# A change to a kernel

A Trainium2 kernel in Tile for eight cores. Each change is traced through the code before it is run; then its result is given, and at the end why.

## The inputs

From the reference program:

~~~python
kernel_name = 'mk_decoder_preln_d1_seqx_r4_af1ab0'
~~~

The reference program's inputs, by name, type and shape, before any split over the cores:

~~~text
x: bfloat16 [2, 512, 1024]
ctx_4096: bfloat16 [2, 1024, 1024]
L0_attn_w_qkv: bfloat16 [1536, 1024]
L0_attn_b_qkv: bfloat16 [1536]
L0_attn_w_o: bfloat16 [1024, 1024]
L0_attn_b_o: bfloat16 [1024]
L0_xattn_x1_scale: bfloat16 [1]
L0_xattn_x1_zp: bfloat16 [1]
L0_xattn_x2_scale: bfloat16 [1]
L0_xattn_x2_zp: bfloat16 [1]
L0_ffn_W_org: bfloat16 [1024, 1024]
L0_ffn_lora_down: bfloat16 [8, 1024, 64]
L0_ffn_lora_up: bfloat16 [8, 64, 1024]
L0_ffn_lora_keys: bfloat16 [8, 128]
L0_ffn_Wq: bfloat16 [128, 1024]
~~~

## The kernel

This version passes the check below. Parts that the changes do not touch are left out, as marked.

~~~python
import numpy as np
import ml_dtypes
from concourse import mybir
import concourse.bass as bass
from concourse.libnrt import PhysicalAddress, logical_to_physical_core_id
DT = mybir.dt.bfloat16
F32 = mybir.dt.float32
ACT = mybir.ActivationFunctionType
ALU = mybir.AluOpType
AX = mybir.AxisListType
EPS = 1e-5
BIG = 1e30
SAFE = 75.0
U8 = mybir.dt.uint8
def input_shard_spec():
    every = ("core_a", "core_b", "hbm")
    return {
        "x": ("core_a", None, None),
        "ctx_4096": ("core_a", ("core_b", "hbm"), None),
        "L0_attn_w_o": (every, None),
        "L0_ffn_W_org": (every, None),
    }
def _consts():
    ident = np.eye(128)
    rot = np.zeros((128, 128))
# ... lines 26 to 53 stand in the diff
        cp = st.enter_context(tc.sbuf_pool(name="consts", bufs=1))
        wk = st.enter_context(tc.sbuf_pool(name="work", bufs=2))
        ps = st.enter_context(tc.psum_pool(name="ps", bufs=1))
        def sb(shape, dt, name):
            return cp.tile(shape, dt, name=name)
        def big(shape, dt, name):
            return ps.tile(shape, dt, name=name, tag="st", bufs=2)
# ... lines 61 to 67 stand in the diff
        brow = sb([1, 384], DT, "brow")
        wsl = [sb([128, 1024], DT, f"wsl{i}") for i in range(2)]
        ctxr = sb([128, 2, 1024], DT, "ctxr")
        cmine = sb([128, 2, 1024], DT, "cmine")
        cq = sb([128, 8, 1024], DT, "cq")
        down = sb([128, 8, 512], DT, "down")
        up = sb([128, 4, 1024], DT, "up")
        wqk = sb([128, 1024], DT, "wqk")
        keys = sb([8, 128], DT, "keys")
        bo = sb([1, 1024], DT, "bo")
        qs = sb([128, 4], DT, "qs")
        wall = [sb([128, 8, 1024], DT, f"wall{i}") for i in range(2)]
        oall = sb([128, 4, 2, 128], DT, "oall")
        sall = sb([1, 4, 8], F32, "sall")
        gath = [sb([128, 8, 256], DT, f"gath{i}") for i in range(4)]
        st.enter_context(tc.manual_schedule(engines={mybir.EngineType.PE, mybir.EngineType.Pool, mybir.EngineType.SP}))
        vt = sb([128, 4, 2, 33], DT, "vt")
        warm_in = sb([128, 512], DT, "warm_in")
        nc.vector.memset(warm_in[:], 0.0)
        st1 = sb([128, 4, 128], DT, "st1")
        nc.gpsimd.memset(st1[:], 0.0)
        unit = sb([128, 64], DT, "unit")
        nc.gpsimd.memset(unit[:], 0.0)
# ... lines 91 to 96 stand in the diff
        nc.scalar.preload_act_table_set("natural_log_exp_and_others")
        nc.sync.dma_start(out=ident[:], in_=ident_d[:])
        def load_x(i):
            nc.sync.dma_start(out=xt[i][:], in_=x[128 * i:128 * i + 128, :])
        load_x(0)
        load_x(1)
        pid = nc.sync.partition_id()
        g4 = nc.sync.snap(pid % 4)
        nc.sync.dma_start(out=wq[0][:], in_=wqkv[bass.ds(g4 * 256, 128), :])
# ... lines 106 to 118 stand in the diff
        for k, n in enumerate(["x1_scale", "x1_zp", "x2_scale", "x2_zp"]):
# ... lines 120 to 132 stand in the diff
        ones_f = sb([1, 128], F32, "ones_f")
        nc.vector.memset(ones_f[:], 1.0)
        epsb = sb([128, 1], F32, "epsb")
        nc.vector.memset(epsb[:], EPS)
        def warm(n):
            t = acc([128, 512], F32, "warm")
            for _ in range(n):
                nc.tensor.matmul(t[:], warm_in[:, 0:128], warm_in[:], start=True, stop=True)
        def evac(k, out_, in_):
            if k % 2:
                nc.vector.tensor_copy(out_, in_)
            else:
                nc.scalar.copy(out_, in_)
        def transpose8(dst, src, k):
            t = big([128, 8, 128], DT, "tp")
            for c in range(8):
                nc.tensor.transpose(t[:, c, :], src[:, 128 * c:128 * c + 128], ident[:])
            evac(k, dst, t[:])
        def ln_stats(halves, lnscale=None):
            s = wk.tile([128, 2, 6], F32, name="bns", tag="bns")
            for h in range(2):
                nc.vector.bn_stats(s[:, h, :], halves[h])
            mv = wk.tile([128, 2], F32, name="mv", tag="mv")
            nc.vector.bn_aggr(mv[:], s[:].rearrange("p a b -> p (a b)"))
            r = wk.tile([128, 1], F32, name="rstd", tag="rstd")
            nc.scalar.activation(r[:], mv[:, 1:2], ACT.Ln, bias=epsb[:])
            if lnscale is None:
                nc.scalar.activation(r[:], r[:], ACT.Exp, scale=-0.5)
            else:
                nc.scalar.activation(r[:], r[:], ACT.Exp, scale=-0.5, bias=lnscale)
            return mv, r
        with tc.collective(replica_groups=[list(range(8))],
                           shared_outs=[wall[0][:], wall[1][:], oall[:], sall[:], cq[:]] + [t[:] for t in gath], sems=9) as cc:
            def fan(sends_of, waits_of, also=None):
                for arm in tc.SwitchCoreId([mybir.EngineType.Pool], n=128):
                    me = arm.logical % 8
                    base = arm.logical - me
                    for group in sends_of(me):
                        tr = []
                        for sem, dst, src, peer, engines in group:
                            pa = PhysicalAddress.from_phys(logical_to_physical_core_id(base + peer, arm.node_id_4), node_id=arm.node_id_4)
                            tr.append(bass.RemoteDMATransfer(
                                dma_engine_mask=engines, srcs=[bass.Src(src)],
                                dsts=[bass.Dst(dst, rid=pa.rid, pnc=pa.pnc, write_sem=sem.sem)]))
                        cc.remote_dma_fused(tr)
                    if also:
                        also()
# ... lines 180 to 186 stand in the diff
            ln1 = sb([128, 4], F32, "ln1")
            rs1 = sb([128, 4], F32, "rs1")
            rs1h = sb([128, 4], F32, "rs1h")
            stT = sb([128, 512], DT, "stT")
            def stats1(i):
                t = wk.tile([128, 2, 6], F32, name="bns", tag="bns")
                for h in range(2):
                    nc.vector.bn_stats(t[:, h, :], xt[i][:, 512 * h:512 * h + 512])
                nc.vector.bn_aggr(mv1[:, i, :], t[:].rearrange("p a b -> p (a b)"))
            def rows1(h):
                two = slice(2 * h, 2 * h + 2)
                nc.scalar.activation(ln1[:, two], mv1[:, two, 1], ACT.Ln, bias=epsb[:])
                nc.scalar.activation(rs1[:, two], ln1[:, two], ACT.Exp, scale=-0.5)
                nc.scalar.activation(st1[:, two, 1], ln1[:, two], ACT.Exp, scale=0.5)
                nc.vector.tensor_scalar(st1[:, two, 0:128:32], mv1[:, two, 0:1].to_broadcast([128, 2, 4]), -1.0, None, ALU.mult)
                nc.vector.tensor_copy(st1[:, two, 2], rs1[:, two])
                nc.vector.tensor_copy(rs1h[:, two], st1[:, two, 2])
                nc.vector.tensor_tensor(st1[:, two, 3], rs1[:, two], rs1h[:, two], ALU.subtract)
            def rows1T(h):
                t = acc([128, 2, 128], DT, "stp")
                for k in range(2):
                    nc.tensor.transpose(t[:, k, :], st1[:, 2 * h + k, :], ident[:])
                nc.scalar.copy(stT[:, 256 * h:256 * h + 256], t[:].rearrange("p a b -> p (a b)"))
# ... lines 210 to 241 stand in the diff
                nc.tensor.matmul(wsp[32 * a:32 * a + 32, :], unit[:, 0:32], wT[:, c, :], start=(c < 4), stop=(c > 4))
            nc.tensor.matmul(wsp[0:32, :], unit[0:1, 32:64], brow[:], start=False, stop=True)
# ... lines 244 to 260 stand in the diff
            nc.vector.reciprocal(inv[:], qf[:, 0:4:2])
            lninv = sb([128, 1], F32, "lninv")
            nc.scalar.activation(lninv[:], inv[:, 0:1], ACT.Ln)
            s12 = sb([128, 1], F32, "s12")
            nc.vector.tensor_tensor(s12[:], qf[:, 0:1], qf[:, 2:3], ALU.mult)
# ... lines 266 to 374 stand in the diff
                    n = 128 * (i + 1)
                    op = acc([128, 256], F32, "op")
                    l = wk.tile([128, 8], F32, name="l", tag="l")
                    for h in range(8):
# ... lines 379 to 386 stand in the diff
                        nc.vector.tensor_scalar(nm_[:], mx[:], -scale, None, ALU.mult)
                        p = wk.tile([128, 512], DT, name="p", tag="p")
                        nc.scalar.activation(p[:, :n], s[:, :n], ACT.Exp, bias=nm_[:], scale=scale, accum_out=l[:, h:h + 1])
                        pt = acc([128, 512], DT, "pt")
                        for j in range(i + 1):
                            nc.tensor.transpose(pt[:, 128 * j:128 * j + 128], p[:, 128 * j:128 * j + 128], ident[:])
                        pb = wk.tile([128, 512], DT, name="pb", tag="pb")
                        nc.vector.tensor_copy(pb[:, :n], pt[:, :n])
                        for j in range(i + 1):
                            nc.tensor.matmul(op[:, 32 * h:32 * h + 32], pb[:, 128 * j:128 * j + 128],
                                             vt[:, j, h // 4, 0:32], start=(j == 0), stop=(j == i))
                    rl8 = wk.tile([128, 8], F32, name="rl8", tag="rl8")
                    nc.vector.reciprocal(rl8[:], l[:])
                    o = wk.tile([128, 256], DT, name="o", tag="o")
                    nc.vector.tensor_tensor(o[:].rearrange("p (h d) -> p h d", h=8), op[:].rearrange("p (h d) -> p h d", h=8),
                                            rl8[:].unsqueeze(2).to_broadcast([128, 8, 32]), ALU.mult)
                    ot = acc([128, 2, 128], DT, "ot")
                    for c in range(2):
                        nc.tensor.transpose(ot[:, c, :], o[:, 128 * c:128 * c + 128], ident[:])
                    nc.vector.tensor_copy(oT[:, i, :, :], ot[:])
            fan(lambda me: [[(cc.sems[3], oall[:, me % 4, :, :], oT[:, peer % 4, :, :], peer, quarter[k]) for k, peer in enumerate(batch(me))]],
                lambda me: [(cc.sems[3], 16, oall[:])])
            nc.gpsimd.memset(down[:, :, 0:1], 0.0)
            nc.gpsimd.memset(up[:, :, 0:1], 0.0)
            for a in range(8):
                nc.sync.dma_start(out=down[:, a, :].rearrange("p (e r) -> p e r", e=8),
                                  in_=ins["L0_ffn_lora_down"][:, 128 * a:128 * a + 128, :].rearrange("e p r -> p e r"))
# ... lines 414 to 420 stand in the diff
                for k in range(n):
                    w = 1024 // n
                    nc.tensor.matmul(dst[k][:], ident_f[:], keep[:, w * k:w * k + w], start=True, stop=False)
                return dst
            r_ = [acc([128, 512], F32, f"r{h}") for h in range(2)]
            for h in range(2):
                cols = slice(512 * h, 512 * h + 512)
                nc.tensor.matmul(r_[h][:], ident[:], xown[:, cols], start=True, stop=False)
                nc.tensor.matmul(r_[h][:], ones_b[0:1, :], bo[:, cols], start=False, stop=False)
            for h in range(2):
                for c in range(8):
                    nc.tensor.matmul(r_[h][:], oall[:, c // 2, c % 2, :], wall[0][:, 4 * h:4 * h + 4, 128 * c:128 * c + 128], start=False, stop=(c == 7))
            r2 = reseed(r_, "x1", 2)
            mv, qa = ln_stats([r_[0][:], r_[1][:]], lnscale=lninv[:])
            qb = sb([128, 1], F32, "qb")
            nc.vector.tensor_scalar(qb[:], mv[:, 0:1], qa[:], qf[:, 1:2], ALU.mult, ALU.subtract)
            nc.vector.tensor_scalar(qb[:], qb[:], -1.0, None, ALU.mult)
            kp = big([128, 8], DT, "kp")
            nc.tensor.transpose(kp[:], keys[:], ident[0:8, 0:8])
            keysT = sb([128, 8], DT, "keysT")
            nc.vector.tensor_copy(keysT[:], kp[:])
            gp = big([128, 8, 8], F32, "gp")
            for c in range(8):
                nc.tensor.matmul(gp[:, c, :], wqk[:, 128 * c:128 * c + 128], keysT[:], start=True, stop=True)
            gt = sb([128, 8, 8], DT, "gt")
            nc.vector.tensor_scalar(gt[:], gp[:], 1.0 / (512.0 * np.sqrt(128.0)), None, ALU.mult)
            qu = sb([128, 1024], U8, "qu")
            q1 = sb([128, 1024], DT, "q1")
            q1T = sb([128, 8, 128], DT, "q1T")
            nc.scalar.activation(qu[:, 0:512], r_[0][:], ACT.Identity, bias=qb[:], scale=qa[:])
            nc.vector.tensor_scalar(qu[:, 512:1024], r_[1][:], qa[:], qb[:], ALU.mult, ALU.add)
            for h in range(2):
                cols = slice(512 * h, 512 * h + 512)
                nc.vector.tensor_scalar(q1[:, cols], qu[:, cols], qf[:, 1:2], s12[:], ALU.subtract, ALU.mult)
                t = big([128, 4, 128], DT, "tq")
                for c in range(4):
                    nc.tensor.transpose(t[:, c, :], q1[:, 512 * h + 128 * c:512 * h + 128 * c + 128], ident[:])
                evac(h, q1T[:, 4 * h:4 * h + 4, :], t[:])
            for h in range(2):
                for c in range(8):
                    nc.tensor.matmul(r2[h][:], q1T[:, c, :], cq[:, c, 512 * h:512 * h + 512], start=False, stop=(c == 7))
            r3 = reseed(r2, "x2", 4)
            mv, r = ln_stats([r2[0][:], r2[1][:]])
            nb = sb([128, 1], F32, "nb")
            nc.vector.tensor_scalar(nb[:], mv[:, 0:1], r[:], -1.0, ALU.mult, ALU.mult)
            y3 = sb([128, 1024], DT, "y3")
            y3T = sb([128, 8, 128], DT, "y3T")
            nc.scalar.activation(y3[:, 0:512], r2[0][:], ACT.Identity, bias=nb[:], scale=r[:])
            nc.vector.tensor_scalar(y3[:, 512:1024], r2[1][:], r[:], nb[:], ALU.mult, ALU.add)
            ty = [acc([128, 4, 128], DT, "ty") for h in range(2)]
            for h in range(2):
                for c in range(4):
                    nc.tensor.transpose(ty[h][:, c, :], y3[:, 512 * h + 128 * c:512 * h + 128 * c + 128], ident[:])
                evac(h, y3T[:, 4 * h:4 * h + 4, :], ty[h][:])
            yp = acc([128, 8], F32, "yp")
            for c in range(8):
                nc.tensor.matmul(yp[:, c:c + 1], y3[:, 128 * c:128 * c + 128], ones_b[:, 0:1], start=True, stop=True)
            ysum = sb([128, 8], DT, "ysum")
            nc.vector.tensor_copy(ysum[:], yp[:])
            hp = acc([128, 4, 128], F32, "hp")
            def lora(e):
                for c in range(8):
                    nc.tensor.matmul(hp[:, e, :], down[:, c, 128 * e:128 * e + 128], y3T[:, c, :], start=(c == 0), stop=(c == 7))
            lora(0)
            sp = acc([1, 8], F32, "sp")
            for c in range(8):
                nc.tensor.matmul(sp[:], ysum[:, c:c + 1], gt[:, c, :], start=(c == 0), stop=(c == 7))
            smine = sb([1, 8], F32, "smine")
            nc.vector.tensor_copy(smine[:], sp[:])
            for e in range(1, 4):
                lora(e)
            fan(lambda me: [[(cc.sems[4], sall[:, me % 4, :], smine[:], peer, 1 << k) for k, peer in enumerate(batch(me))]],
                lambda me: [(cc.sems[4], 4, sall[:])])
            def base(k):
                for c in range(8):
                    nc.tensor.matmul(r3[k][:], y3T[:, c, :], wall[1][:, 2 * k:2 * k + 2, 128 * c:128 * c + 128], start=False, stop=False)
            base(0)
            base(1)
            sc = sb([1, 8], F32, "sc8")
            nc.vector.tensor_reduce(sc[:], sall[:].rearrange("p r e -> p e r"), AX.X, ALU.add)
            smx = sb([1, 1], F32, "smx")
            nc.vector.tensor_reduce(smx[:], sc[:], AX.X, ALU.max)
            nc.vector.tensor_scalar(smx[:], smx[:], -1.0, None, ALU.mult)
            se = sb([1, 8], F32, "se")
            sl = sb([1, 1], F32, "sl")
            nc.scalar.activation(se[:], sc[:], ACT.Exp, bias=smx[:], accum_out=sl[:])
            nc.vector.reciprocal(sl[:], sl[:])
            nc.vector.tensor_scalar(se[:], se[:], sl[:], None, ALU.mult)
            cb = acc([128, 8], F32, "cb")
# ... lines 510 to 514 left out
            nc.vector.tensor_tensor(hT[:], hp[:], cv[:].unsqueeze(2).to_broadcast([128, 4, 128]), ALU.mult)
            res = [sb([128, 256], DT, f"res{k}") for k in range(4)]
            for k in range(4):
                if k > 1:
                    base(k)
                for e in range(4):
                    nc.tensor.matmul(r3[k][:], hT[:, e, :], up[:, e, 256 * k:256 * k + 256], start=False, stop=(e == 3))
                evac(k, res[k][:], r3[k][:])
# ... lines 523 to 528 left out
~~~

## The check

Each version is built for the chip and then run in the instruction-level simulator with its race detector on. The run must end, and the outputs must be finite and agree with the reference within bounds. A version can fail by a data race, a semaphore race, a deadlock, NaN or inf, wrong values, a read of memory that it has not written, or a refusal by the build. The simulator fills memory that was never written with NaN and refuses most reads of bytes that still belong to an earlier tile. Tile gives a tile its slot at its first write; tiles of one tag take their slots in the order in which the code first writes them, while other ready work may be reordered; a deadlock over slots is found when the kernel is built. The race detector takes semaphore waits and drains, with what follows from them, as order. Queue order serves between TensorE's matmuls and transposes, except in the row-tile case below; on another engine it does not order a compute instruction's write after an earlier compute instruction's read, whatever the distance. It also counts as data races, when nothing orders them, two engines on one PSUM bank and 32-partition quadrant, reads included; two matmuls from different row tiles of one tiling mode into one bank and quadrant; and two Pool instructions in which different Q7 cores both read or both write the same 16 partitions, the cores being counted from each operand's start partition. A wait on an engine's compute instruction covers its earlier compute instructions. Most reads of SBUF or PSUM bytes last written under another tensor's name are refused, padding included.

## Change 1, to the kernel above

~~~diff
--- before.py
+++ after.py
@@ -26,28 +26,28 @@
     for j in range(64):
         rot[2 * j + 1, 2 * j] = -1.0
         rot[2 * j, 2 * j + 1] = 1.0
-    krep = np.zeros((128, 4, 128))
+    krep = np.zeros((128, 2, 128))
     for h in range(2):
+        sl = slice(32 * h, 32 * h + 32)
         for a in range(4):
-            sl = slice(32 * h, 32 * h + 32)
-            so = slice(32 * a, 32 * a + 32)
-            krep[sl, 2 * h, so] = ident[sl, sl]
-            krep[sl, 2 * h + 1, so] = rot[sl, sl]
+            krep[sl, 0, 32 * a:32 * a + 32] = ident[sl, sl]
+            krep[sl, 1, 32 * a:32 * a + 32] = rot[sl, sl]
     mask = np.where(np.arange(128)[None, :] <= np.arange(128)[:, None], 0.0, -BIG)
     inv = 1.0 / 10000.0 ** (np.arange(0, 32, 2) / 32.0)
     ang = np.arange(512)[None, :] * inv[:, None]
-    cos = np.repeat(np.cos(ang), 2, axis=0)
-    sin = np.repeat(np.sin(ang), 2, axis=0)
-    late = np.concatenate([rot, krep.reshape(128, 512), mask, np.tile(cos, (4, 1)), np.tile(sin, (4, 1))], axis=1)
-    return ident.astype(ml_dtypes.bfloat16), late.astype(ml_dtypes.bfloat16)
+    cos = np.tile(np.repeat(np.cos(ang), 2, axis=0), (4, 1))
+    sin = np.tile(np.repeat(np.sin(ang), 2, axis=0), (4, 1))
+    late = np.concatenate([rot, krep.reshape(128, 256), cos, sin], axis=1)
+    return [a.astype(ml_dtypes.bfloat16) for a in (ident, late, mask)]
 def kernel(tc, ins, outs):
     nc = tc.nc
     x, ctx = ins["x"][0], ins["ctx_4096"][0]
     wqkv, bqkv = ins["L0_attn_w_qkv"], ins["L0_attn_b_qkv"]
     out = outs[0].rearrange("b s d -> (b s) d")
-    ident_np, late_np = _consts()
+    ident_np, late_np, mask_np = _consts()
     ident_d = nc.inline_tensor(ident_np, name="ident_tab")
     late_d = nc.inline_tensor(late_np, name="late_tab")
+    mask_d = nc.inline_tensor(mask_np, name="mask_tab")
     scale = 1.0 / np.sqrt(32.0)
     import contextlib
     with contextlib.ExitStack() as st:
@@ -61,7 +61,8 @@
         def acc(shape, dt, name):
             return ps.tile(shape, dt, name=name, tag="acc", bufs=4)
         ident = sb([128, 128], DT, "ident")
-        late = sb([128, 128 + 512 + 128 + 1024], DT, "late")
+        late = sb([128, 128 + 256 + 1024], DT, "late")
+        mask = sb([128, 128], DT, "mask")
         xt = [sb([128, 1024], DT, f"xt{i}") for i in range(4)]
         xown = sb([128, 1024], DT, "xown")
         wq = [sb([128, 1024], DT, f"wq{i}") for i in range(3)]
@@ -91,6 +92,9 @@
         nc.gpsimd.memset(unit[:, 0:1], 1.0)
         nc.gpsimd.memset(unit[:, 33:34], 1.0)
         nc.gpsimd.memset(vt[:], 1.0)
+        keep = sb([128, 128], DT, "keep")
+        nc.gpsimd.memset(keep[:], 1.0)
+        nc.gpsimd.affine_select(keep[:], keep[:], pattern=[[1, 128]], compare_op=ALU.is_ge, fill=0.0, base=0, channel_multiplier=-1)
         parts = sb([4, 128], DT, "parts")
         nc.gpsimd.memset(parts[:], 1.0)
         nc.gpsimd.affine_select(parts[:], parts[:], pattern=[[0, 128]], compare_op=ALU.is_ge, fill=0.0, base=-2, channel_multiplier=1)
@@ -106,13 +110,13 @@
         nc.sync.dma_start(out=wq[2][0:64, :], in_=wqkv[bass.ds(g4 * 64 + 1024, 64), :])
         nc.sync.dma_start(out=wq[2][64:128, :], in_=wqkv[bass.ds(g4 * 64 + 1280, 64), :])
         nc.sync.dma_start(out=wq[1][:], in_=wqkv[bass.ds(g4 * 256 + 128, 128), :])
-        load_x(2)
-        load_x(3)
         b1 = bqkv[:].unsqueeze(0)
         nc.sync.dma_start(out=brow[:, 0:256], in_=b1[:, bass.ds(g4 * 256, 256)])
         nc.sync.dma_start(out=brow[:, 256:320], in_=b1[:, bass.ds(g4 * 64 + 1024, 64)])
         nc.sync.dma_start(out=brow[:, 320:384], in_=b1[:, bass.ds(g4 * 64 + 1280, 64)])
         nc.sync.dma_start(out=late[:], in_=late_d[:])
+        load_x(2)
+        load_x(3)
         nc.sync.dma_start(out=ctxr[:], in_=ctx.rearrange("(a p) d -> p a d", p=128))
         nc.sync.dma_start(out=wsl[0][:], in_=ins["L0_attn_w_o"][:, :])
         nc.sync.dma_start(out=wsl[1][:], in_=ins["L0_ffn_W_org"][:, :])
@@ -120,13 +124,13 @@
             nc.scalar.dma_start(out=qs[:, k:k + 1], in_=ins["L0_xattn_" + n][:].unsqueeze(0).to_broadcast([128, 1]))
         nc.sync.dma_start(out=xown[:], in_=x[bass.ds(g4 * 128, 128), :])
         nc.sync.dma_start(out=bo[:], in_=ins["L0_attn_b_o"][:].unsqueeze(0))
+        nc.sync.dma_start(out=mask[:], in_=mask_d[:])
         nc.sync.dma_start(out=keys[:], in_=ins["L0_ffn_lora_keys"][:, :])
         nc.sync.dma_start(out=wqk[:], in_=ins["L0_ffn_Wq"][:, :])
         rot = late[:, 0:128]
-        krep = late[:, 128:640].rearrange("p (k m) -> p k m", k=4)
-        mask = late[:, 640:768]
-        cos = late[:, 768:1280]
-        sin = late[:, 1280:1792]
+        krep = late[:, 128:384].rearrange("p (k m) -> p k m", k=2)
+        cos = late[:, 384:896]
+        sin = late[:, 896:1408]
         ones_b = sb([128, 128], DT, "ones_b")
         nc.vector.memset(ones_b[:], 1.0)
         ident_f = sb([128, 128], F32, "ident_f")
@@ -180,7 +184,7 @@
                     for sem, n, buf in waits_of(me):
                         cc.wait_inc(sem, n, acquire=[buf])
             batch = lambda me: [4 * (me // 4) + k for k in range(4)]
-            xT = sb([128, 8, 512], DT, "xT")
+            xT = [sb([128, 8, 256], DT, f"xT{h}") for h in range(2)]
             wT = sb([128, 8, 384], DT, "wT")
             ws = [sb([128, 8, 128], DT, f"ws{k}") for k in range(2)]
             mv1 = sb([128, 4, 2], F32, "mv1")
@@ -210,32 +214,103 @@
             def share(k):
                 inc = cc.remote_dma_broadcast_einops(wall[k][:], ws[k][:].rearrange("p a b -> p (a b)"), remote_sem=cc.sems[k], repeat="R p f -> S p R f")
                 cc.wait_inc(cc.sems[k], inc, acquire=[wall[k][:]])
-            mm = {i: acc([128, 512], F32, f"mm{i}") for i in (0, 2, 1)}
+            mm = {}
             def project(i, half):
+                mm[i, half] = acc([128, 256], F32, "mm")
+                for c in range(8):
+                    nc.tensor.matmul(mm[i, half][:], wT[:, c, 128 * i:128 * i + 128], xT[half][:, c, :], start=(c == 0), stop=False)
+            def project_end(i, half):
+                nc.tensor.matmul(mm[i, half][:], wst[:, 128 * i:128 * i + 128], stT[:, 256 * half:256 * half + 256], start=False, stop=True)
+            cosr = [sb([128, 256], DT, f"cosr{h}") for h in range(2)]
+            sinr = [sb([128, 256], DT, f"sinr{h}") for h in range(2)]
+            def angles(half):
                 tok = slice(256 * half, 256 * half + 256)
-                for c in range(8):
-                    nc.tensor.matmul(mm[i][:, tok], wT[:, c, 128 * i:128 * i + 128], xT[:, c, tok], start=(c == 0), stop=False)
-            def project_end(i, half):
-                tok = slice(256 * half, 256 * half + 256)
-                nc.tensor.matmul(mm[i][:, tok], wst[:, 128 * i:128 * i + 128], stT[:, tok], start=False, stop=True)
+                rb = acc([128, 256], F32, "rb")
+                nc.tensor.matmul(rb[:], parts[:], stT[0:4, tok], start=True, stop=True)
+                nc.vector.tensor_tensor(cosr[half][:], rb[:], cos[:, tok], ALU.mult)
+                nc.vector.tensor_tensor(sinr[half][:], rb[:], sin[:, tok], ALU.mult)
+            t12, raws = {}, {}
+            def turn(i, half):
+                n = 64 if i == 2 else 128
+                raw = wk.tile([128, 256], DT, name="raw", tag="raw", bufs=6)
+                nc.scalar.copy(raw[:], mm[i, half][:])
+                t1 = wk.tile([128, 256], DT, name="t1", tag="t1", bufs=6)
+                t2 = wk.tile([128, 256], DT, name="t2", tag="t2", bufs=6)
+                nc.vector.tensor_tensor(t1[:n], raw[:n, :], cosr[half][:n, :], ALU.mult)
+                nc.vector.tensor_tensor(t2[:n], raw[:n, :], sinr[half][:n, :], ALU.mult)
+                t12[i, half] = t1, t2
+                raws[i, half] = raw
+            qT = [[sb([128, 256], DT, f"qT{g}{h}") for h in range(2)] for g in range(2)]
+            kT = [[sb([128, 256], DT, f"kT{g}{h}") for h in range(2)] for g in range(2)]
+            def rope(i, half, k):
+                t1, t2 = t12[i, half]
+                m = acc([128, 256], F32, "mr")
+                nc.tensor.matmul(m[:], ident[:], t1[:], start=True, stop=False)
+                nc.tensor.matmul(m[:], rot, t2[:], start=False, stop=True)
+                evac(k, qT[i][half][:], m[:])
+            def rope_k(half, k):
+                t1, t2 = t12[2, half]
+                for g in range(2):
+                    rows = slice(32 * g, 32 * g + 32)
+                    m = acc([128, 256], F32, "mr")
+                    nc.tensor.matmul(m[:], krep[rows, 0, :], t1[rows, :], start=True, stop=False)
+                    nc.tensor.matmul(m[:], krep[rows, 1, :], t2[rows, :], start=False, stop=True)
+                    evac(k + g, kT[g][half][:], m[:])
+            def turn_v(half):
+                vp = acc([128, 2, 64], DT, "vp")
+                for j in range(2):
+                    nc.tensor.transpose(vp[:, j, :], raws[2, half][64:128, 128 * j:128 * j + 128], ident[64:128, 64:128])
+                two = slice(2 * half, 2 * half + 2)
+                for g in range(2):
+                    nc.vector.tensor_tensor(vt[:, two, g, 0:32], vp[:, :, 32 * g:32 * g + 32], rs1[:, two].unsqueeze(2).to_broadcast([128, 2, 32]), ALU.mult)
+            oT = sb([128, 4, 2, 128], DT, "oT")
+            P = {}
+            def scores(p, blocks, by):
+                s = big([128, 2, 4, 128], F32, "s")
+                for b, (g, i, j) in enumerate(blocks):
+                    for t in range(2):
+                        rows = slice(64 * p + 32 * t, 64 * p + 32 * t + 32)
+                        nc.tensor.matmul(s[:, t, b, :], kT[g][j // 2][rows, 128 * (j % 2):128 * (j % 2) + 128],
+                                         qT[g][i // 2][rows, 128 * (i % 2):128 * (i % 2) + 128], start=True, stop=True)
+                e = wk.tile([128, 2, 4, 128], DT, name="P", tag="P", bufs=8)
+                n = len(blocks)
+                nc.scalar.activation(e[:, :, :n], s[:, :, :n], ACT.Exp, scale=scale)
+                d = [b for b, (g, i, j) in enumerate(blocks) if i == j]
+                diag = e[:, :, d[0]:d[-1] + 1, :]
+                if by is nc.gpsimd:
+                    nc.gpsimd.affine_select(diag, diag, pattern=[[0, 2], [0, len(d)], [1, 128]], compare_op=ALU.is_ge, fill=0.0, base=0, channel_multiplier=-1)
+                else:
+                    nc.vector.tensor_tensor(diag, diag, keep[:].unsqueeze(1).unsqueeze(1).to_broadcast([128, 2, len(d), 128]), ALU.mult)
+                for b, (g, i, j) in enumerate(blocks):
+                    for t in range(2):
+                        P[g, i, j, 2 * p + t] = e[:, t, b, :]
+            def values(g, i):
+                av = acc([128, 4, 33], F32, "av")
+                for a in range(4):
+                    for j in range(i + 1):
+                        nc.tensor.matmul(av[:, a, :], P[g, i, j, a], vt[:, j, g, :], start=(j == 0), stop=(j == i))
+                rl = wk.tile([128, 4], F32, name="rl", tag="rl")
+                nc.vector.reciprocal(rl[:], av[:, :, 32])
+                o = wk.tile([128, 4, 32], DT, name="on", tag="on", bufs=4)
+                nc.vector.tensor_tensor(o[:], av[:, :, 0:32], rl[:].unsqueeze(2).to_broadcast([128, 4, 32]), ALU.mult)
+                return o
+            def flip(g, i, o):
+                t = acc([128, 128], DT, "ot")
+                nc.tensor.transpose(t[:], o[:].rearrange("p a d -> p (a d)"), ident[:])
+                nc.vector.tensor_copy(oT[:, i, g, :], t[:])
             nc.gpsimd.tensor_copy(ident_f[:], ident[:])
             warm(6)
             stats1(0)
-            transpose8(xT[:, :, 0:128], xt[0], 0)
+            transpose8(xT[0][:, :, 0:128], xt[0], 0)
             stats1(1)
-            transpose8(xT[:, :, 128:256], xt[1], 0)
+            transpose8(xT[0][:, :, 128:256], xt[1], 0)
             rows1(0)
             transpose8(wT[:, :, 0:128], wq[0], 1)
+            project(0, 0)
             transpose8(wT[:, :, 256:384], wq[2], 0)
-            project(0, 0)
             rows1T(0)
-            transpose8(wT[:, :, 128:256], wq[1], 0)
-            stats1(2)
-            stats1(3)
-            rows1(1)
-            transpose8(xT[:, :, 256:384], xt[2], 0)
             project(2, 0)
-            transpose8(xT[:, :, 384:512], xt[3], 1)
+            transpose8(wT[:, :, 128:256], wq[1], 1)
             wsp = acc([128, 384], F32, "wsp")
             for c in range(8):
                 a = c % 4
@@ -244,17 +319,21 @@
             wst = sb([128, 384], DT, "wst")
             nc.scalar.copy(wst[:], wsp[:])
             project(1, 0)
-            rows1T(1)
+            project_end(0, 0)
+            project_end(2, 0)
+            project_end(1, 0)
             for i in (0, 2, 1):
-                project_end(i, 0)
-            rb = acc([128, 512], F32, "rb")
-            nc.tensor.matmul(rb[:], parts[:], stT[0:4, :], start=True, stop=True)
-            project(0, 1)
-            project_end(0, 1)
-            cosr = sb([128, 512], DT, "cosr")
-            sinr = sb([128, 512], DT, "sinr")
-            nc.vector.tensor_tensor(cosr[:], rb[:], cos, ALU.mult)
-            nc.vector.tensor_tensor(sinr[:], rb[:], sin, ALU.mult)
+                turn(i, 0)
+            angles(0)
+            stats1(2)
+            transpose8(xT[1][:, :, 0:128], xt[2], 0)
+            stats1(3)
+            transpose8(xT[1][:, :, 128:256], xt[3], 0)
+            rows1(1)
+            rope(0, 0, 1)
+            rope_k(0, 0)
+            rope(1, 0, 1)
+            turn_v(0)
             qf = sb([128, 4], F32, "qf")
             nc.vector.tensor_copy(qf[:], qs[:])
             inv = sb([128, 2], F32, "inv")
@@ -266,109 +345,67 @@
             for a in range(2):
                 u = wk.tile([128, 1024], U8, name="cu", tag="cu")
                 nc.vector.tensor_scalar(u[:], ctxr[:, a, :], inv[:, 1:2], qf[:, 3:4], ALU.mult, ALU.add)
-                nc.vector.tensor_scalar(cmine[:, a, :], u[:], qf[:, 3:4], None, ALU.subtract)
-            t12 = {}
-            def turn(i):
-                n = 64 if i == 2 else 128
-                raw = sb([128, 512], DT, f"raw{i}")
-                nc.scalar.copy(raw[:], mm[i][:])
-                t1 = wk.tile([128, 512], DT, name="t1", tag="t1", bufs=3)
-                t2 = wk.tile([128, 512], DT, name="t2", tag="t2", bufs=3)
-                nc.vector.tensor_tensor(t1[:n], raw[:n, :], cosr[:n, :], ALU.mult)
-                nc.vector.tensor_tensor(t2[:n], raw[:n, :], sinr[:n, :], ALU.mult)
-                t12[i] = t1, t2
-                return raw
-            def rope(i, h, k):
-                n = 64 if i == 2 else 128
-                t1, t2 = t12[i]
-                m = acc([128, 512], F32, "mm")
-                nc.tensor.matmul(m[:], ident[:] if i < 2 else krep[:64, 2 * h, :], t1[:n, :], start=True, stop=False)
-                nc.tensor.matmul(m[:], rot if i < 2 else krep[:64, 2 * h + 1, :], t2[:n, :], start=False, stop=True)
-                d = sb([128, 512], DT, f"rope{i}_{h}")
-                evac(k, d[:], m[:])
-                return d
-            turn(0)
+                nc.gpsimd.tensor_scalar(cmine[:, a, :], u[:], qf[:, 3:4], None, ALU.subtract)
+            project(0, 1)
+            rows1T(1)
             project(2, 1)
+            project_end(0, 1)
             project_end(2, 1)
-            vraw = turn(2)
-            qT, kT = [rope(0, 0, 1), None], [None, None]
+            angles(1)
+            turn(0, 1)
+            turn(2, 1)
+            for p in range(2):
+                scores(p, [(0, 1, 0), (0, 1, 1), (0, 0, 0)], nc.vector)
             project(1, 1)
             project_end(1, 1)
-            kT[0] = rope(2, 0, 0)
-            turn(1)
+            turn(1, 1)
+            rope(0, 1, 1)
+            rope_k(1, 0)
+            for p in range(2):
+                scores(p, [(1, 1, 0), (1, 1, 1), (1, 0, 0)], nc.vector)
+            turn_v(1)
+            rope(1, 1, 1)
             transpose8(ws[0][:], wsl[0], 0)
-            vp = acc([128, 4, 64], DT, "vp")
-            for j in range(4):
-                nc.tensor.transpose(vp[:, j, :], vraw[64:128, 128 * j:128 * j + 128], ident[64:128, 64:128])
-            for g in range(2):
-                nc.vector.tensor_tensor(vt[:, :, g, 0:32], vp[:, :, 32 * g:32 * g + 32], rs1[:].unsqueeze(2).to_broadcast([128, 4, 32]), ALU.mult)
-            kT[1] = rope(2, 1, 0)
-            qT[1] = rope(1, 0, 1)
             transpose8(ws[1][:], wsl[1], 1)
             quarter = [0xF << (4 * k) for k in range(4)]
             fan(lambda me: [[(cc.sems[2], cq[:, 2 * (me % 4):2 * (me % 4) + 2, :], cmine[:], peer, quarter[k]) for k, peer in enumerate(batch(me))]],
                 lambda me: [(cc.sems[2], 16, cq[:])], lambda: (share(0), share(1)))
             nm = sb([1, 4], F32, "nm")
             flag = sb([1, 1], mybir.dt.int32, "flag")
-            def bound():
-                for k, pair in enumerate((qT, kT)):
-                    nrm = acc([1, 512], F32, "nrm")
-                    for h in range(2):
-                        sq = wk.tile([128, 512], DT, name="sq", tag="sq")
-                        nc.vector.tensor_tensor(sq[:], pair[h][:], pair[h][:], ALU.mult)
-                        nc.tensor.matmul(nrm[:], ones_b[:, 0:1], sq[:], start=(h == 0), stop=(h == 1))
-                    nc.vector.tensor_reduce(nm[:, k:k + 1], nrm[:], AX.X, ALU.max)
-                nc.vector.tensor_scalar(flag[:], nm[:, 0:1], nm[:, 1:2], 4.0 * 32.0 * SAFE * SAFE, ALU.mult, ALU.is_gt)
-            oT = sb([128, 4, 2, 128], DT, "oT")
-            def scores(p, blocks):
-                s = big([128, 2, 4, 128], F32, "s")
-                for b, (g, i, j) in enumerate(blocks):
-                    for t in range(2):
-                        if i == j:
-                            nc.tensor.matmul(s[:, t, b, :], mask, ident[:], start=True, stop=False)
-                    for t in range(2):
-                        rows = slice(64 * p + 32 * t, 64 * p + 32 * t + 32)
-                        nc.tensor.matmul(s[:, t, b, :], kT[g][rows, 128 * j:128 * j + 128], qT[g][rows, 128 * i:128 * i + 128], start=(i != j), stop=True)
-                e = wk.tile([128, 2, 4, 128], DT, name="P", tag="P", bufs=8)
-                nc.scalar.activation(e[:], s[:], ACT.Exp, scale=scale)
-                for b, (g, i, j) in enumerate(blocks):
-                    for t in range(2):
-                        P[g, i, j, 2 * p + t] = e[:, t, b, :]
-            def values(g, i):
-                av = acc([128, 4, 33], F32, "av")
-                for a in range(4):
-                    for j in range(i + 1):
-                        nc.tensor.matmul(av[:, a, :], P[g, i, j, a], vt[:, j, g, :], start=(j == 0), stop=(j == i))
-                rl = wk.tile([128, 4], F32, name="rl", tag="rl")
-                nc.vector.reciprocal(rl[:], av[:, :, 32])
-                o = wk.tile([128, 4, 32], DT, name="on", tag="on", bufs=3)
-                nc.vector.tensor_tensor(o[:], av[:, :, 0:32], rl[:].unsqueeze(2).to_broadcast([128, 4, 32]), ALU.mult)
-                return o
-            def flip(g, i, o):
-                t = acc([128, 128], DT, "ot")
-                nc.tensor.transpose(t[:], o[:].rearrange("p a d -> p (a d)"), ident[:])
-                nc.vector.tensor_copy(oT[:, i, g, :], t[:])
-            P = {}
-            todo, flips = [], []
-            b3 = lambda g: [(g, 3, j) for j in range(4)]
-            b20 = lambda g: [(g, 2, 0), (g, 2, 1), (g, 2, 2), (g, 0, 0)]
-            b1 = [(0, 1, 0), (0, 1, 1), (1, 1, 0), (1, 1, 1)]
-            for blocks, done in ((b3(0), [(0, 3)]), (b20(0), [(0, 2), (0, 0)]), (b3(1), [(1, 3)]), (b20(1), [(1, 2), (1, 0)]), (b1, [(0, 1), (1, 1)])):
+            sqs = {}
+            def squares(k, pair):
+                for g in range(2):
+                    for half in range(2):
+                        sqs[k, g, half] = wk.tile([128, 256], DT, name="sq", tag="sq", bufs=8)
+                        nc.gpsimd.tensor_tensor(sqs[k, g, half][:], pair[g][half][:], pair[g][half][:], ALU.mult)
+            def norms(k):
+                nrm = acc([1, 2, 256], F32, "nrm")
+                for half in range(2):
+                    for g in range(2):
+                        nc.tensor.matmul(nrm[:, half, :], ones_b[:, 0:1], sqs[k, g, half][:], start=(g == 0), stop=(g == 1))
+                nc.vector.tensor_reduce(nm[:, k:k + 1], nrm[:], AX.XY, ALU.max)
+            todo = [(0, 0), (0, 1), (1, 0), (1, 1)]
+            flips = []
+            for step, (g, i) in enumerate(((0, 2), (0, 3), (1, 3), (1, 2))):
                 for p in range(2):
-                    scores(p, blocks)
+                    scores(p, [(g, i, j) for j in range(i + 1)], nc.vector if step == 3 else nc.gpsimd)
                     for f in flips:
                         flip(*f)
                     flips = []
-                    if p == 0:
-                        for v in todo:
-                            flips.append((*v, values(*v)))
-                todo = done
-                if done == [(1, 3)]:
-                    bound()
+                    now, todo = (todo[:2], todo[2:]) if len(todo) > 1 else (todo, [])
+                    for v in now:
+                        flips.append((*v, values(*v)))
+                    if step < 2 and p == 1:
+                        squares(step, (qT, kT)[step])
+                    if step == 3 and p == 0:
+                        norms(0)
+                todo.append((g, i))
+            norms(1)
             for v in todo:
                 flips.append((*v, values(*v)))
             for f in flips:
                 flip(*f)
+            nc.vector.tensor_scalar(flag[:], nm[:, 0:1], nm[:, 1:2], 4.0 * 32.0 * SAFE * SAFE, ALU.mult, ALU.is_gt)
             unsafe = nc.values_load(flag[0:1, 0:1], engines=(mybir.EngineType.PE, mybir.EngineType.Activation, mybir.EngineType.DVE), min_val=0, max_val=1)
             with tc.If(unsafe, preferred_fallthrough_block=False):
                 for i in range(4):
@@ -379,8 +416,10 @@
                         r0 = 32 * (h % 4)
                         rows = slice(r0, r0 + 32)
                         s = acc([128, 512], F32, "mm")
-                        nc.tensor.matmul(s[:, :n], qT[h // 4][rows, 128 * i:128 * i + 128], kT[h // 4][rows, :n], start=True, stop=False)
-                        nc.tensor.matmul(s[:, n - 128:n], ident[:], mask, start=False, stop=True)
+                        for j in range(i + 1):
+                            nc.tensor.matmul(s[:, 128 * j:128 * j + 128], qT[h // 4][i // 2][rows, 128 * (i % 2):128 * (i % 2) + 128],
+                                             kT[h // 4][j // 2][rows, 128 * (j % 2):128 * (j % 2) + 128], start=True, stop=(j < i))
+                        nc.tensor.matmul(s[:, n - 128:n], ident[:], mask[:], start=False, stop=True)
                         mx = wk.tile([128, 1], F32, name="mx", tag="mx")
                         nc.vector.tensor_reduce(mx[:], s[:, :n], AX.X, ALU.max)
                         nm_ = wk.tile([128, 1], F32, name="nm_", tag="nm_")
@@ -414,7 +453,7 @@
             nc.sync.dma_start(out=up[:], in_=ins["L0_ffn_lora_up"].rearrange("e r o -> (e r) o").rearrange("(c p) o -> p c o", p=128))
             warm(2)
             def reseed(src, name, n):
-                keep = sb([128, 1024], F32, name + "s")
+                keep = wk.tile([128, 1024], F32, name="seed", tag="seed", bufs=1)
                 for h in range(2):
                     nc.scalar.copy(keep[:, 512 * h:512 * h + 512], src[h][:])
                 dst = [acc([128, 512], F32, f"{name}{k}") for k in range(2)] if n == 2 else [t[:, k, 0:256] for t in (big([128, 2, 512], F32, name + "a"), big([128, 2, 512], F32, name + "b")) for k in range(2)]
~~~

### Trace

1. Hunks in order.
- `_consts`: `krep` becomes [128,2,128]. `mask` leaves `late` for its own table. `cos` and `sin` are tiled before the concatenation, so `late` has 128+256+512+512 = 1408 columns.
- Tiles: `late` shrinks, and `mask` and `keep` are new. Pool builds `keep`.
- Loads: `load_x(2)` and `load_x(3)` move after `late`, and `mask` gets a DMA.
- `xT` splits into two halves of [128,8,256]. `mm` becomes one `acc` tile per (i, half).
- New per-half functions: `angles`, `turn`, `rope`, `rope_k`, `turn_v`. `scores` masks after Exp by a multiply or an `affine_select`.
- The driver order of projections, turns and scores is rewritten. `cmine` is written on Pool. `bound` becomes `squares` and `norms`.
- The slow branch indexes per-half tiles. `reseed` uses a work tile, tag `seed`, bufs 1.

2. Tables. `rot` is `late[:, 0:128]`, `krep` 128:384, `cos` 384:896, `sin` 896:1408. The last ends at 1408, the width of both the tile and the table. `_consts` returns three arrays and three names take them. `mask` is loaded by `nc.sync.dma_start(out=mask[:], in_=mask_d[:])` before its only reader in the slow branch. These agree.

3. `keep`. The `affine_select` value is free index minus partition, kept at >= 0. In `scores` the output is `kT` transposed times `qT`, so partitions are keys and the free axis is queries; keeping query >= key is causal. In `_consts`, `mask` is zero where column <= row, row being the query, which is the same triangle. For blocks (0,1,0),(0,1,1),(0,0,0) `d` = [1,2] and the slice is 1:3; for i=3 `d` = [3]. Every diagonal block is covered and no other.

4. PSUM banks in `scores`. `s` is [128,2,4,128] fp32, 4 KiB, two banks. `t`=0 writes bank 0 with rows 64p and `t`=1 writes bank 1 with rows 64p+32. Do two row tiles meet in one bank? Within a tile, no; on slot reuse the ACT read of the old tile stands between. `s[:, :, :n]` reads only the blocks written, 3 of 4 in the three-block calls. In `rope_k` both matmuls of one `m` take the same `rows`, and each g has its own `acc` tile, hence its own bank. This closes.

5. `acc` slots, first half, in PE order (PE is under `manual_schedule`). `warm` finishes with no reader. `mm[0,0]` opens, then `stp`, freed by the scalar copy in `rows1T(0)`. Next come `mm[2,0]`, `wsp` and `mm[1,0]`: with `mm[0,0]` that is four live tiles on four slots. `wsp` is freed by `nc.scalar.copy(wst[:], wsp[:])`, which needs only earlier matmuls. The three `project_end` calls need `wst` and `stT[:, 0:256]`, both written. No slot cycle up to here.

6. The next printed lines of the driver are
`for i in (0, 2, 1): turn(i, 0)` and then `angles(0)`.
Inside `turn`: `nc.vector.tensor_tensor(t1[:n], raw[:n, :], cosr[half][:n, :], ALU.mult)`, and the same with `sinr[half]`. Who has written `cosr[0]` by then? The only writer printed is in `angles`: `nc.vector.tensor_tensor(cosr[half][:], rb[:], cos[:, tok], ALU.mult)`. The allocation `cosr = [sb(...) for h in range(2)]` has no memset or DMA behind it. First trip: i=0, half=0, n=128 reads `cosr[0][:128]` and `sinr[0][:128]`. Second trip: i=2, n=64 reads rows 0 to 63. Third trip: i=1 reads 128 rows. All six reads stand in the code before `angles(0)`.

7. Could the scheduler put `angles(0)` first? Dependencies are recorded in the order of the code. A read with no earlier write gets no read-after-write edge; the later write gets a write-after-read edge on the six reads. So `angles(0)` is held behind them. DVE is not manually ordered, but this edge fixes the direction. No schedule lets `cosr[0]` be filled first.

8. Does the second half share this? There the order is `angles(1)`, `turn(0, 1)`, `turn(2, 1)`, and later `turn(1, 1)`. `cosr[1]` and `sinr[1]` are written before each reader. Only half 0 is wrong.

9. What do the reads find? `cosr` and `sinr` sit in the `consts` pool with bufs 1, each name once, so no earlier tile of the same name left a value there. The bytes are unwritten, and the simulator has NaN in them. Carried on, `t1` and `t2` would take NaN into `qT[0][0]` and `kT[0][0]`, and so into the scores. The read itself comes well before any output. A builder that gives slots at first write might already object to a tile read with no write behind it; nothing printed settles that, and the defect is the same read.

10. Remaining places, briefly.
- `P`, bufs 8: four tiles from the two early calls, a fifth at step 0 p=0, after which `values(0,0)` and `values(0,1)` free two. A sixth at p=1 frees two more through group 1. Eight is never exceeded.
- `on`, bufs 4: at most two pending, plus two new after the flips.
- `sq`, bufs 8: four per `squares` call, two calls, so eight tiles before any reuse.
- `nm`: `norms(0)` and `norms(1)` write columns 0 and 1 before `flag` reads them.
- Pool operands: `cmine`, `sq` and `diag` are in SBUF. The Trainium skill's PSUM page bars GpSimd only from PSUM.
- `turn_v(0)` uses `rs1` columns 0:2 after `rows1(0)`; `turn_v(1)` uses 2:4 after `rows1(1)`.
- Slow branch: the j loop writes disjoint 128-column blocks; the start of a later block clears bits, not data, as the PSUM page says, and only block i accumulates on.
- `seed`, bufs 1: the second `reseed` write follows the matmuls that read the first. In space, `seed` replaces two 4 KiB tiles by one, against 2 KiB more for `sq`, so growth is no concern.

11. Weighing. One fault is certain on every schedule: `turn(0, 0)`, `turn(2, 0)` and `turn(1, 0)` read `cosr[0]` and `sinr[0]` before `angles(0)` writes them. It is met early, before attention. No data race arises from it, since the later write is ordered after the reads. The forecast is a read of never-written memory; NaN further on, or a stop in the build over the tile without a writer, are the less likely names for the same fault.

Verdict before the run: it reads memory that it has not written, or goes out of bounds (chance of passing: 3 in 100).

### Result

The version read memory that it had not written, or went out of bounds.

~~~text
concourse.bass_interp.WorkerFailure: Worker process crashed during simulation: 1 (exit code 1), 2 (exit code 1), 3 (exit code 1), 4 (exit code 1), 5 (exit code 1), 6 (exit code 1), 7 (exit code 1), 8 (exit code 1)
Worker 1 raised RuntimeError: Attempt to read data for sbuf tensor cosr0_200 (id: 57) accessed memory that's uninitialized
(The other workers' errors are in this exception's `raised`, and on stderr.)
~~~

## Trying a fix

Step 6 found this fault. The message's `cosr0_200` is `cosr[0]`, which `turn(i, 0)` reads before `angles(0)` writes it; workers 1 to 8 all crash, the order being the same everywhere. The repair must put the writer of `cosr[0]` and `sinr[0]` first. Half 1 already does so.

~~~diff
--- before.py
+++ after.py
@@ -323,7 +323,7 @@
             project_end(2, 0)
             project_end(1, 0)
+            angles(0)
             for i in (0, 2, 1):
                 turn(i, 0)
-            angles(0)
             stats1(2)
             transpose8(xT[1][:, :, 0:128], xt[2], 0)
~~~

`angles(0)` needs only `parts`, `late` and `stT[:, 0:256]`, all produced earlier, and fills both tables before the six reads. Its `rb` now opens beside three live `mm` tiles, exactly four `acc` slots; `wsp` is released by the copy into `wst`, which the `project_end` matmuls already need. SBUF totals stay the same. The risk left is a later fault in the rewritten attention that the early crash hid; the other orders and counts check out. Chance of passing: 83 in 100.

The patched version passed the check.

The pass confirms that half 0 of the rotation tables was the only fault that this check meets, and that attention after it ran through; the patched version was not run on a chip. The patch cures the fault: both tables are filled before the six reads. It takes back nothing else of the change.

## Why change 1 failed

The given check decides the case: most reads of bytes never written are refused, this one among them. Dependencies follow code order, so a late write can only be held behind earlier reads and is never moved in front of them. Before the change, one full-width `cosr` and one `sinr` were written ahead of `turn(0)`, which protected every reader.

A chip would be harmed too, though this was not run there: by the code, the half-0 rotations would multiply by whatever SBUF held, spoiling queries and keys of the first 256 tokens.

The trace in hindsight. The forecast was right, and steps 6 and 7 decided it; both hold. Step 10 has a slip that changes nothing: the four early `P` tiles come from four `scores` calls in two loops, not from two calls. Steps 9 and 11 left open whether the builder would object first or NaN would show further on. The result settles both: the program was built, and the simulator refused the read itself. The slot count of step 5 was borne out, since the patched version, with `rb` as the fourth live `acc` tile, was built and passed. No step rested on left-out lines.

To carry over. When a change moves a tile's writer or its readers, or splits one tile into several, check for each tile that the write stands in the code before the first read, calls to helpers followed through, since a later write is never scheduled in front of an earlier read.
